# A change to a kernel

A Trainium2 kernel in raw Bass. Each change is traced through the code before it is run; then its result is given, and at the end why.

## The inputs

From the reference program:

~~~python
kernel_name = 'mk_gnn_resnorm_d1_gnn_r8_1375a5'
_drawn_inputs = setup_inputs
def setup_inputs(seed: int=0):
    np.random.seed(seed)
    _w = jnp.asarray
    def _rec_inputs():
        import jax
        import jax.numpy as jnp
        _gk = jax.random.key(seed)
        x = -0.000202 + 1 * jax.random.normal(jax.random.fold_in(_gk, 1), (6250, 128), jnp.float32)
        _s = jax.random.randint(jax.random.fold_in(_gk, 2), (50000,), 0, 6250, jnp.int32)
        _d = jax.random.randint(jax.random.fold_in(_gk, 3), (50000,), 0, 6250, jnp.int32)
        _loop = jnp.arange(6250, dtype=jnp.int32)
        src = jnp.concatenate([_s, _d, _loop])
        dst = jnp.concatenate([_d, _s, _loop])
        _o = jnp.argsort(dst, stable=True)
        src = src[_o]
        dst = dst[_o]
        edge_type_40 = jax.random.randint(jax.random.fold_in(_gk, 13), (106250,), 0, 40, jnp.int32)
        return (x, src, dst, edge_type_40)
    x, src, dst, edge_type_40 = _rec_inputs()
    def _L0_gnn_setup():
        import jax, jax.numpy as jnp
        import numpy as np
        N, E, D, R = (6250, 200000, 128, 40)
        DIFFUSION_STEPS = 1
        key = jax.random.key(seed)
        ks = jax.random.split(key, 8)
        return {'h': jax.random.normal(ks[0], (N, D), dtype=jnp.float32), 'rFeatures': jax.random.normal(ks[1], (R, D), dtype=jnp.float32), 'relation_weights': jax.random.normal(ks[2], (R, D, D), dtype=jnp.float32) * (1.0 / np.sqrt(D)), 'loop_weight': jax.random.normal(ks[3], (D, D), dtype=jnp.float32) * (1.0 / np.sqrt(D)), 'norm': jax.random.uniform(ks[4], (N, 1), dtype=jnp.float32), 'edge_src': jax.random.randint(ks[5], (E,), 0, N, dtype=jnp.int32), 'edge_dst': jax.random.randint(ks[6], (E,), 0, N, dtype=jnp.int32), 'edge_type': jax.random.randint(ks[7], (E,), 0, R, dtype=jnp.int32)}
    _L0_gnn_all = _L0_gnn_setup()
    _L0_gnn_in = {k: v for k, v in _L0_gnn_all.items() if k in ('rFeatures', 'relation_weights', 'loop_weight')}
    del _L0_gnn_all
    return {'x': x, 'src': src, 'dst': dst, 'edge_type_40': edge_type_40, 'L0_gnn_rFeatures': _L0_gnn_in['rFeatures'], 'L0_gnn_relation_weights': _L0_gnn_in['relation_weights'], 'L0_gnn_loop_weight': _L0_gnn_in['loop_weight']}
def setup_inputs(seed=0):
    import zlib
    import numpy as np
    out = dict(_drawn_inputs(seed))
    spreads = {}
    factors = {}
    for name, (base, spread) in spreads.items():
        noise = np.random.default_rng([zlib.crc32(name.encode()), seed]).standard_normal(out[name].shape)
        drawn = base * np.exp(spread * noise) if base else spread * noise
        out[name] = jnp.asarray(drawn.astype(out[name].dtype))
    for name, factor in factors.items():
        out[name] = (out[name] * factor).astype(out[name].dtype)
    return out
~~~

## The kernel

This version passes the check below. Parts that the changes do not touch are left out, as marked.

~~~python
from contextlib import ExitStack
import concourse.bass as bass
from concourse import mybir
ALU = mybir.AluOpType
AX = mybir.AxisListType
F32 = mybir.dt.float32
BF16 = mybir.dt.bfloat16
FP16 = mybir.dt.float16
I32 = mybir.dt.int32
F32R = mybir.dt.float32r
P = 128
N, E, D, R = 6250, 106250, 128, 40
EPS = 1e-05
BANK = 512
BLOCK = P
BLOCKS = -(-N // BLOCK)
LAST_ROWS = N - (BLOCKS - 1) * BLOCK
TPB = 17
TILES = BLOCKS * TPB
FULL = E // P
REST = E - FULL * P
assert TILES * P >= E
WIN = 12
COLS = R + 1
SEGS = 4
SEG = BLOCK + WIN
AHEAD = 5
COLS_T = TILES + TPB
POS = 20
POS_LOAD = 4
ROUND_SHIFT = 10
ROUND_MULT = -(-(1 << ROUND_SHIFT) // SEGS)
assert all(b * ROUND_MULT >> ROUND_SHIFT == b // SEGS for b in range(BLOCKS + 1))
HOTS = 9
HALF = 8
HALVES = [range(0, HALF), range(HALF, TPB)]
BANKS = 6
REUSE = 5
assert AHEAD >= REUSE
PAIR = 2
assert HALF % PAIR == 0
SAFE = 10
SUMS_FROM = 13
SUMS_LATE = 12
LAST_LATE = 8
LAST_SUMS_FROM = 11
LAST_SHARE = 3
FIN_LAST_AT = 10
FIN_AT, DEG_AT = 8, 16
LN_STEPS = 9
W_LOAD = 5
W_LOADS = R // W_LOAD + 1
CHECKS = 7
CLEARS = range(0, 1), range(1, 2)
USED = -(-E // P)
RAW = 2 * TPB
GROUPS = -(-TPB // 2)
LAST = BLOCKS - 1
FREE_W = 25
G_NODES = 448
G_CHUNKS = BLOCKS * BLOCK // G_NODES
G_RELS = 4
G_GROUPS = R // G_RELS
G_SETUP = 2
G_STEPS = 3 + R + 3 * G_CHUNKS
assert G_CHUNKS * G_NODES == BLOCKS * BLOCK and G_GROUPS * G_RELS == R
PARTS = 2
assert USED > LAST * TPB + SUMS_FROM and R % W_LOAD == 0 and FREE_W % W_LOAD == 0
def bank_of(k):
    return k % BANKS
assert all(bank_of(k) != bank_of(n % TPB) for k in range(TPB) for n in range(k + 1, k + REUSE))
def hot_of(k):
    return HOTS - 1 if k == TPB - 1 else k % (HOTS - 1)
def build(nc, x, src_main, src_rest, dst_main, dst_rest, type_main, type_rest, r_features, relation_w, loop_w, out):
    with ExitStack() as ctx:
        def sb(name, shape, dt):
            return ctx.enter_context(nc.sbuf_tensor(name, shape, dt))
        def psum(name, shape, dt=F32):
            return ctx.enter_context(nc.psum_tensor(name, shape, dt))
        def sem(name):
            return ctx.enter_context(nc.semaphore(name))
        w = sb("w", [P, COLS, D], F32)
        loop = sb("loop", [P, D], F32)
        ident = sb("ident", [P, P], F32)
        ones = sb("ones", [P, P], F32)
        src = sb("src", [P, COLS_T], I32)
        dst_f = sb("dst_f", [P, COLS_T], F32)
        typ_f = sb("typ_f", [P, COLS_T], F32)
        rel_f = sb("rel_f", [P, COLS_T], F32)
        key_f = sb("key_f", [P, COLS_T], F32)
        pos = sb("pos", [1, BLOCKS * POS], I32)
        iota = sb("iota", [P, R * WIN], FP16)
        ring = sb("ring", [P, COLS, SEGS * SEG], F32)
        def pieces(flat):
            at = 0
            while True:
                cols = yield (flat[:, at - cols:at] if at else None)
                at += cols
                assert at <= flat.shape[1]
        def pieces_in(flat):
            made = pieces(flat)
            next(made)
            return made.send
        piece = pieces_in(w[:, 0:FREE_W, :].rearrange("p r d -> p (r d)"))
        dst, typ = (piece(COLS_T).bitcast(I32) for _ in range(2))
        head, head_next, head_seg, head_off, head_gap, blk_i, rounds, pos_2d = (
            piece(POS)[0:BLOCKS].bitcast(I32) for _ in range(8))
        after = piece(TILES)
        iota_i = piece(R * WIN).bitcast(I32)
# ... lines 110 to 114 left out
        piece = pieces_in(ring[:].rearrange("p r n -> p (r n)"))
        g_agg, g_cnt = piece(BLOCKS * BLOCK), piece(BLOCKS * BLOCK)
        g_rows, g_rows_t, g_msg, g_type = (piece(P) for _ in range(4))
        g_hot, g_mask, g_from = piece(G_NODES), piece(R), piece(G_CHUNKS)
        g_src = sb("g_src", [P, 1], I32)
        raw = sb("raw", [P, RAW, D], F32)
        rows = sb("rows", [P, TPB, PARTS, D], F32R)
        hot = sb("hot", [P, HOTS, R * WIN], F32R)
        hot_node = sb("hot_node", [P, TPB, WIN], BF16)
        hot_type = sb("hot_type", [P, TPB, P], BF16)
        cnt_last = sb("cnt_last", [P, LAST_ROWS], F32)
        agg_sb = sb("agg_sb", [P, BLOCK], F32)
        cnt_sb = sb("cnt_sb", [P, BLOCK], F32)
        deg = sb("deg", [P, 1], F32)
# ... lines 129 to 131 left out
        norm = sb("norm", [P, 1], F32)
        h_sb = sb("h_sb", [P, D], F32)
        x_blk = sb("x_blk", [P, D], F32)
        y_sb = sb("y_sb", [P, D], F32)
        y_sum = sb("y_sum", [P, 1], F32)
        y_mid = sb("y_mid", [P, D], F32)
        y_sq = sb("y_sq", [P, D], F32)
        rstd = sb("rstd", [P, 1], F32)
        out_sb = sb("out_sb", [P, D], F32)
        banks = [psum(f"win_ps{b}", [P, BANK]) for b in range(BANKS)]
        win_ps = [b[:, 0:COLS * WIN].rearrange("p (r n) -> p r n", n=WIN) for b in banks]
        agg_ps = psum("agg_ps", [P, BLOCK])
        fin_ps = psum("fin_ps", [P, D + 1])
# ... lines 145 to 157 left out
        loop_done = sem("loop_done")
        padded = sem("padded")
        iota_done = sem("iota_done")
        const_done = sem("const_done")
        zeros_done = sem("zeros_done")
        types_padded = sem("types_padded")
        high_done = sem("high_done")
        low_done = sem("low_done")
        meta = sem("meta")
        lo_spread = sem("lo_spread")
        pos_done = sem("pos_done")
        pos_ready = sem("pos_ready")
        ring_zero = sem("ring_zero")
# ... lines 171 to 179 left out
        g_parts = sem("g_parts")
        gathered = [sem(f"gathered{k}") for k in range(TPB)]
        types_ready = sem("types_ready")
        hot_ready = sem("hot_ready")
        tile_done = sem("tile_done")
# ... lines 185 to 195 left out
        last_counted = sem("last_counted")
        def at_least(eng, s, v):
            if not isinstance(v, int) or v > 0:
                eng.wait_ge(s, v)
        def known(i, low):
            return not isinstance(i, int) or i >= low
        def known_less(i, high):
            return not isinstance(i, int) or i < high
        def seg_start(eng, block):
            if isinstance(block, int):
                return block % SEGS * SEG
            return eng.snap((block % SEGS) * SEG, min_val=0, max_val=(SEGS - 1) * SEG)
        def clear_ring(copy, segs):
            for s in segs:
                copy(ring[:, :, s * SEG:s * SEG + WIN], zeros[:])
                ins = copy(ring[:, :, s * SEG + BLOCK:(s + 1) * SEG], zeros[:])
            ins.then_inc(ring_zero, 1)
        def tiles_of(i):
            return min(TPB, USED - i * TPB) if isinstance(i, int) else TPB
        def group_of(t):
            return t // TPB * GROUPS + t % TPB // 2
        def pair_ahead(i, k):
            j = k // 2 + 1
            return (i, j) if j < GROUPS else (i + 1, 0)
        def pair_rows(i, j):
            n = min(2 * j + 2, tiles_of(i)) - 2 * j
            at = slice(2 * j, 2 * j + n)
            if isinstance(i, int):
                start = i % 2 * TPB + 2 * j
                return at, raw[:, start:start + n]
            start = (i % 2) * TPB + 2 * j
            return at, raw[:, bass.ds(start, n)]
        def window(eng, regs, i, k):
            if k % POS_LOAD == 0:
                n = min(POS_LOAD, TPB - k)
                at = i * POS + k
                eng.load(regs[k:k + n], pos[0:1, at:at + n] if isinstance(i, int) else pos[0:1, bass.ds(at, n)])
            return eng.snap(regs[k], min_val=0, max_val=SEGS * SEG - WIN)
        def path(eng, in_order, in_general):
            eng.wait_ge(path_known, 1)
            which = eng.alloc_register(f"path_{eng.engine.name}")
            eng.load(which, general[0:1, 0:1])
            with eng.If_eq(which, 0):
                in_order()
            with eng.Else():
                in_general()
        def g_tiles(tile):
            def loop_on(eng):
                tile(0)
                with eng.Fori(1, TILES) as t:
                    tile(t)
            return loop_on
        def column(t):
            return slice(t, t + 1) if isinstance(t, int) else bass.ds(t, 1)
        def nodes(c):
            return slice(c * BLOCK, (c + 1) * BLOCK) if isinstance(c, int) else bass.ds(c * BLOCK, BLOCK)
        def g_finish(eng, step):
            step(3, False, False, False, True)
            with eng.Fori(4, BLOCKS + 1) as i:
                step(i, False, False, False, True)
            for i in range(BLOCKS + 1, BLOCKS + 3):
                step(i, False, False, False, True)
        block = ctx.enter_context(nc.Block())
        @block.sync
        def _(sp):
            sp.dma_start(src[:, 0:TPB], src_main[:, 0:TPB]).then_inc(first_src_loaded, 16)
            for t, main in ((dst, dst_main), (typ, type_main)):
                sp.dma_start(t[:, 0:FULL], main).then_inc(edges_loaded, 16)
            sp.wait_ge(padded, 1)
            for t, rest in ((dst, dst_rest), (typ, type_rest)):
                sp.dma_start(t[0:REST, FULL:FULL + 1], rest).then_inc(edges_loaded, 16)
            sp.dma_start(src[:, TPB:FULL], src_main[:, TPB:FULL]).then_inc(src_loaded, 16)
            sp.dma_start(src[0:REST, FULL:FULL + 1], src_rest).then_inc(src_loaded, 16)
            sp.dma_start(loop[:], loop_w).then_inc(loop_loaded, 16)
            sp.dma_start(x_blk[:], x[0:P, :]).then_inc(x_blk_loaded, 16)
            sp.wait_ge(const_done, 1)
            sp.dma_start(w[0:R, R, :], r_features).then_inc(w_loaded, 16)
            sp.wait_ge(pos_done, 1)
            sp.dma_start(pos[:].rearrange("o (b k) -> o b k", k=POS)[:, :, 0:TPB], pos_2d[:, 0:TPB]).then_inc(pos_ready, 16)
            w_v = relation_w.rearrange("r d f -> d r f")
            for r in range(FREE_W, R, W_LOAD):
                sp.dma_start(w[:, r:r + W_LOAD, :], w_v[:, r:r + W_LOAD]).then_inc(w_loaded, 16)
            sp.wait_ge(pos_ready, 16)
            for r in range(0, FREE_W, W_LOAD):
                sp.dma_start(w[:, r:r + W_LOAD, :], w_v[:, r:r + W_LOAD]).then_inc(w_loaded, 16)
            sp.wait_ge(src_loaded, 2 * 16)
            def in_order():
                pass
            def g_load(t):
                if not isinstance(t, int):
                    sp.wait_ge(g_step, t * G_STEPS + G_SETUP)
                sp.dma_start(g_src[:], src[:, column(t)]).then_inc(g_idx, 16)
            path(sp, in_order, lambda: g_tiles(g_load)(sp))
        @block.gpsimd
        def _(pool):
            nc.gpsimd.memset(src[:, FULL:], 0)
            nc.gpsimd.memset(typ[:, FULL:], 0)
            nc.gpsimd.memset(dst[:, FULL:], N).then_inc(padded, 1)
# ... lines 294 to 299 left out
            nc.gpsimd.iota(blk_i, pattern=[[0, POS]], base=0, channel_multiplier=1).then_inc(iota_done, 1)
            pool.wait_ge(const_done, 1)
            nc.gpsimd.affine_select(out=ident[:], in_=ident[:], compare_op=ALU.not_equal, fill=1.0, base=0,
                                    pattern=[[-1, P]], channel_multiplier=1).then_inc(const_done, 1)
            def gather(t):
                i, k = divmod(t, TPB)
                if i:
                    pool.wait_ge(gathered[k], i * 16)
                if t >= RAW:
                    pool.wait_ge(low_done, group_of(t - RAW) + 1)
                n = min(P, E - t * P)
                pool.indirect_dma_start(
                    raw[0:n, t % RAW], None, x, bass.IndirectOffsetOnAxis(ap=src[0:n, t:t + 1], axis=0)).then_inc(
                        gathered[k], 16)
            pool.wait_ge(first_src_loaded, 16)
            for t in range(TPB):
                gather(t)
            def in_order():
                pool.wait_ge(src_loaded, 2 * 16)
                for t in range(TPB, USED):
                    gather(t)
            def g_gather():
                pool.indirect_dma_start(g_rows, None, x, bass.IndirectOffsetOnAxis(ap=g_src[:], axis=0)).then_inc(
                    g_gathered, 16)
            def in_general():
                for k in range(TPB):
                    pool.wait_ge(gathered[k], 16)
                pool.wait_ge(g_step, G_SETUP)
                pool.wait_ge(g_idx, 16)
                g_gather()
                want, then = (pool.alloc_register(f"g_want{n}") for n in range(2))
                pool.reg_mov(then, 2 * 16)
                with pool.Fori(1, TILES):
                    pool.reg_mov(want, then)
                    pool.wait_ge(g_idx, want)
                    pool.reg_add(then, want, 16)
                    g_gather()
            path(pool, in_order, in_general)
        @block.scalar
        def _(act):
# ... lines 340 to 343 left out
                    "(b k) -> b k", k=TPB)).then_inc(heads_loaded, 16)
                act.dma_start(t[whole_blocks:whole_blocks + 1, 0:more], dst_main[
                    0:1, skip + whole_blocks * TPB:FULL]).then_inc(heads_loaded, 16)
                act.dma_start(t[whole_blocks:whole_blocks + 1, more:more + 1], dst_rest[0:1, :]).then_inc(heads_loaded, 16)
            act.wait_ge(zeros_done, 1)
            clear_ring(nc.scalar.copy, CLEARS[1])
            def high(i, j):
                at, whole = pair_rows(i, j)
                for k in range(at.start, at.stop):
                    act.wait_ge(gathered[k], (i + 1) * 16)
                nc.scalar.copy(rows[:, at, 0], whole).then_inc(high_done, 1)
            regs = [act.alloc_register(f"act_pos{k}") for k in range(TPB)]
            def step(i, tiles, sums, late, fin):
                if tiles and isinstance(i, int):
                    act.wait_ge(pos_ready, 16)
                for k in range(TPB):
                    if tiles and k < tiles_of(i):
                        t = i * TPB + k
                        if k % 2 == 0:
                            ahead, j = pair_ahead(i, k)
                            if known_less(ahead, BLOCKS) and 2 * j < tiles_of(ahead):
                                high(ahead, j)
                        if k == 0:
                            if isinstance(i, int) and i == 0:
                                act.wait_ge(ring_zero, len(CLEARS))
                            if known(i, 1):
                                act.wait_ge(cleared, i)
                        start = window(act, regs, i, k)
                        act.wait_ge(tile_done, t + 1)
                        at_least(act, copied, t)
                        nc.scalar.copy(ring[:, :, bass.ds(start + 1, WIN - 1)],
                                       win_ps[bank_of(k)][:, :, 1:WIN]).then_inc(copied, 1)
                    if late and k == 8:
                        c = i - 2
                        if known(i, 3):
                            act.wait_ge(merged, i - 2)
                        at_least(act, fin_done, c)
                        if not tiles or not known(i, 3):
                            act.wait_ge(copied, min(i * TPB, USED))
                            act.wait_ge(added, min(i * TPB, USED))
                        s = seg_start(act, c)
                        nc.scalar.copy(cnt_sb[:], ring[:, R, bass.ds(s, BLOCK)] if not isinstance(s, int) else
                                       ring[:, R, s:s + BLOCK]).then_inc(agg_ready, 1)
                    if late and k == (SUMS_LATE - 1 if known_less(i, LAST) else LAST_LATE):
                        act.wait_ge(sums_done, i - 1)
                        nc.scalar.copy(agg_sb[:], agg_ps[:]).then_inc(agg_ready, 1)
                    if fin:
                        c = i - 3
                        if k == 5:
                            act.wait_ge(ln, c * LN_STEPS + 1)
                            nc.scalar.sqrt(deg_root[:], deg[:]).then_inc(rooted, 1)
                        if k == 10 and known_less(i, BLOCKS + 2):
                            act.wait_ge(ln, c * LN_STEPS + 4)
                            nxt = x[(c + 1) * P:min((c + 2) * P, N), :] if isinstance(c, int) else x[
                                bass.ds((c + 1) * P, P), :]
                            act.dma_start(x_blk[0:nxt.shape[0], :], nxt).then_inc(x_blk_loaded, 16)
                        if k == 12:
                            act.wait_ge(ln, c * LN_STEPS + 7)
                            nc.scalar.sqrt(var_root[:], var_eps[:]).then_inc(rooted, 1)
                        if k == 16:
                            act.wait_ge(ln, (c + 1) * LN_STEPS)
                            to = out[c * P:min((c + 1) * P, N), :] if isinstance(c, int) else out[bass.ds(c * P, P), :]
                            act.dma_start(to, out_sb[0:to.shape[0], :]).then_inc(stored, 16)
            def g_turn(t):
                act.wait_ge(g_turned, t + 1)
                nc.scalar.copy(g_rows_t, g_turn_ps).then_inc(g_copied, 1)
            def g_finish_step(i, tiles, sums, late, fin):
                c = i - 3
                act.wait_ge(g_step, G_SETUP + TILES * G_STEPS)
                at_least(act, fin_done, c)
                nc.scalar.copy(cnt_sb[:], g_cnt[:, nodes(c)]).then_inc(agg_ready, 1)
                act.wait_ge(sums_done, c + 1)
                nc.scalar.copy(agg_sb[:], agg_ps[:]).then_inc(agg_ready, 1)
                step(i, tiles, sums, late, fin)
            def in_general():
                g_tiles(g_turn)(act)
                g_finish(act, g_finish_step)
            def root_of_degree(c):
                act.wait_ge(ln, c * LN_STEPS + 1)
                nc.scalar.sqrt(deg_root[:], deg[:]).then_inc(rooted, 1)
            def next_x(c):
                n = min(P, N - (c + 1) * P)
                act.wait_ge(ln, c * LN_STEPS + 4)
                act.dma_start(x_blk[0:n, :], x[(c + 1) * P:(c + 1) * P + n, :]).then_inc(x_blk_loaded, 16)
            def root_and_store(c):
                n = min(P, N - c * P)
                act.wait_ge(ln, c * LN_STEPS + 7)
                nc.scalar.sqrt(var_root[:], var_eps[:]).then_inc(rooted, 1)
                act.wait_ge(ln, (c + 1) * LN_STEPS)
                act.dma_start(out[c * P:c * P + n, :], out_sb[0:n, :]).then_inc(stored, 16)
            def drain():
                s = seg_start(act, LAST - 1)
                act.wait_ge(merged, LAST - 1)
                act.wait_ge(fin_done, LAST - 1)
                nc.scalar.copy(cnt_sb[:], ring[:, R, s:s + BLOCK]).then_inc(agg_ready, 1)
                root_of_degree(LAST - 2)
                act.wait_ge(merged, LAST)
                s = seg_start(act, LAST)
                nc.scalar.copy(cnt_last[:], ring[:, R, s:s + LAST_ROWS]).then_inc(agg_ready, 1)
                next_x(LAST - 2)
                root_and_store(LAST - 2)
                act.wait_ge(sums_done, LAST)
                nc.scalar.copy(agg_sb[:], agg_ps[:]).then_inc(agg_ready, 1)
                root_of_degree(LAST - 1)
                next_x(LAST - 1)
                root_and_store(LAST - 1)
                root_of_degree(LAST)
                act.wait_ge(sums_done, LAST + 1)
                nc.scalar.copy(agg_sb[:, 0:LAST_ROWS], last_agg_ps).then_inc(agg_ready, 1)
                root_and_store(LAST)
            def in_order():
                high(0, 0)
                run(act, step)
                drain()
            path(act, in_order, in_general)
            act.wait_ge(stored, BLOCKS * 16)
        @block.vector
        def _(dve):
            done = [0]
            def chain(ins):
                done[0] += 1
                ins.then_inc(meta, 1)
                dve.wait_ge(meta, done[0])
# ... lines 467 to 498 left out
            nc.vector.tensor_reduce(worst[0:BLOCKS, 4:5], rounds[:, tiles], AX.X, ALU.max)
            nc.vector.tensor_reduce(worst[0:BLOCKS, 5:6], rounds[:, tiles], AX.X, ALU.min)
            chain(nc.vector.tensor_reduce(worst[0:BLOCKS, 6:7], rounds[:, SAFE:TPB], AX.X, ALU.min))
            for n, (op, limit) in enumerate(((ALU.is_lt, 0), (ALU.is_gt, 0), (ALU.is_gt, WIN - 1), (ALU.is_gt, WIN - 1),
                                             (ALU.is_gt, 1), (ALU.is_lt, -1), (ALU.is_lt, 0))):
                ins = nc.vector.tensor_scalar(broken[:, n:n + 1], worst[:, n:n + 1], float(limit), None, op)
            ins.then_inc(broken_done, 1)
            dve.wait_ge(broken_summed, 1)
            chain(nc.vector.reduce_sum(broken_sum[:], broken_ps, AX.X))
            nc.vector.tensor_copy(general[0:1, 0:1], broken_sum[:]).then_inc(path_known, 1)
            nc.vector.scalar_tensor_tensor(out=head_off[:, tiles], in0=head_seg[:, tiles], scalar=float(SEG),
                                           in1=head_off[:, tiles], op0=ALU.mult, op1=ALU.add)
            chain(nc.vector.tensor_scalar(rounds[:, tiles], head_seg[:, tiles], float(ROUND_MULT), None, ALU.mult))
            chain(nc.vector.tensor_scalar(rounds[:, tiles], rounds[:, tiles], ROUND_SHIFT, None, ALU.arith_shift_right))
            nc.vector.scalar_tensor_tensor(out=pos_2d[:, tiles], in0=rounds[:, tiles], scalar=-float(SEGS * SEG),
                                           in1=head_off[:, tiles], op0=ALU.mult, op1=ALU.add).then_inc(pos_done, 1)
            dve.wait_ge(const_done, 2)
            dve.wait_ge(loop_loaded, 16)
            nc.vector.tensor_tensor(loop[:], loop[:], ident[:], ALU.add).then_inc(loop_done, 1)
            regs = [dve.alloc_register(f"dve_pos{k}") for k in range(TPB)]
            def low(i, j):
                at, whole = pair_rows(i, j)
                dve.wait_ge(high_done, i * GROUPS + j + 1)
                nc.vector.tensor_tensor(rows[:, at, 1], whole, rows[:, at, 0].bitcast(F32), ALU.subtract).then_inc(low_done, 1)
            def one_hot(t, buffer):
                nc.vector.tensor_scalar(hot[:, buffer], iota[:], key_f[:, column(t)], None, ALU.is_equal).then_inc(
                    hot_ready, 1)
            def one_hot_types(i, h):
                ks, t = HALVES[h], i * TPB + HALVES[h][0]
                n = len(ks)
                ts = slice(t, t + n) if isinstance(t, int) else bass.ds(t, n)
                at = slice(ks[0], ks[0] + n)
                nc.vector.tensor_tensor(
                    hot_node[:, at], iota[:, 0:WIN].unsqueeze(1).to_broadcast([P, n, WIN]),
                    rel_f[:, ts].unsqueeze(2).to_broadcast([P, n, WIN]), ALU.is_equal)
                nc.vector.tensor_tensor(
                    hot_type[:, at, 0:R], iota[:, 0:R].unsqueeze(1).to_broadcast([P, n, R]),
                    typ_f[:, ts].unsqueeze(2).to_broadcast([P, n, R]), ALU.is_equal).then_inc(types_ready, 1)
            def finish(c, k, ps=fin_ps, n=P):
                if k == 3:
                    if ps is fin_ps:
                        dve.wait_ge(fin_done, c + 1)
                    else:
                        dve.wait_ge(last_counted, 1)
                    nc.vector.tensor_scalar(deg[0:n], ps[0:n, D:D + 1], 1.0, None, ALU.max).then_inc(ln, 1)
                if k == 6:
                    dve.wait_ge(rooted, 2 * c + 1)
                    nc.vector.reciprocal(norm[:], deg_root[:]).then_inc(ln, 1)
                if k == 7:
                    dve.wait_ge(ln, c * LN_STEPS + 2)
                    if ps is not fin_ps:
                        dve.wait_ge(fin_done, c + 1)
                    nc.vector.tensor_scalar(h_sb[0:n], ps[0:n, 0:D], norm[0:n], 0.0, ALU.mult, ALU.max).then_inc(ln, 1)
                if k == 8:
                    dve.wait_ge(ln, c * LN_STEPS + 3)
                    dve.wait_ge(x_blk_loaded, (c + 1) * 16)
                    nc.vector.tensor_tensor(y_sb[:], h_sb[:], x_blk[:], ALU.add).then_inc(ln, 1)
                if k == 9:
                    dve.wait_ge(ln, c * LN_STEPS + 4)
                    nc.vector.reduce_sum(y_sum[:], y_sb[:], AX.X).then_inc(ln, 1)
                if k == 10:
                    dve.wait_ge(ln, c * LN_STEPS + 5)
                    nc.vector.tensor_scalar(y_mid[:], y_sb[:], float(D), y_sum[:], ALU.mult, ALU.subtract).then_inc(ln, 1)
                if k == 11:
                    dve.wait_ge(ln, c * LN_STEPS + 6)
                    nc.vector.tensor_tensor_reduce(out=y_sq[:], in0=y_mid[:], in1=y_mid[:], scale=1.0 / D ** 3, scalar=EPS,
                                                   op0=ALU.mult, op1=ALU.add, accum_out=var_eps[:]).then_inc(ln, 1)
                if k == 13:
                    dve.wait_ge(rooted, 2 * c + 2)
                    nc.vector.reciprocal(rstd[:], var_root[:]).then_inc(ln, 1)
                if k == 14:
                    dve.wait_ge(ln, c * LN_STEPS + 8)
                    at_least(dve, stored, c * 16)
                    nc.vector.tensor_scalar(out_sb[:], y_mid[:], rstd[:], 1.0 / D, ALU.mult, ALU.mult).then_inc(ln, 1)
            def merge(i, tiles):
                dve.wait_ge(added, i * TPB + SAFE if tiles else USED)
                if not tiles:
                    dve.wait_ge(copied, USED)
                head, tail = seg_start(dve, i - 1), seg_start(dve, i - 2)
                nc.vector.tensor_tensor(
                    ring[:, :, bass.ds(head, WIN)], ring[:, :, bass.ds(head, WIN)],
                    ring[:, :, bass.ds(tail + BLOCK, WIN)], ALU.add).then_inc(merged, 1)
            def clear(i):
                if known(i, 2):
                    dve.wait_ge(merged, i - 1)
                    dve.wait_ge(sums_done, i - 1)
                    dve.wait_ge(agg_ready, 2 * (i - 2) + 1)
                old = seg_start(dve, i - 2)
                nc.vector.tensor_copy(ring[:, :, bass.ds(old, WIN)], zeros[:])
                nc.vector.tensor_copy(ring[:, :, bass.ds(old + BLOCK, WIN)], zeros[:]).then_inc(cleared, 1)
            def step(i, tiles, sums, late, fin):
                c = i - 3
                for k in range(TPB):
                    if sums and known(i, 2) and k == SAFE:
                        merge(i, tiles)
                    if tiles and k < tiles_of(i):
                        t = i * TPB + k
                        if k % 2 == 0:
                            ahead, j = pair_ahead(i, k)
                            if known_less(ahead, BLOCKS) and 2 * j < tiles_of(ahead):
                                low(ahead, j)
                        if k == 4:
                            one_hot_types(i, 1)
                        if k == 14 and known_less(i, LAST):
                            clear(i)
                        if k == 13 and known_less(i, LAST):
                            one_hot_types(i + 1, 0)
                        if known_less(t + AHEAD, USED):
                            one_hot(t + AHEAD, hot_of((k + AHEAD) % TPB))
                        start = window(dve, regs, i, k)
                        dve.wait_ge(copied, t + 1)
                        at_least(dve, added, t)
                        if k == 0 and known(i, 1):
                            dve.wait_ge(cleared, i)
                        a = ring[:, :, bass.ds(start, 1)]
                        nc.vector.tensor_tensor(a, a, win_ps[bank_of(k)][:, :, 0:1], ALU.add).then_inc(added, 1)
                    if fin:
                        finish(c, k)
            def drain():
                merge(LAST + 1, False)
                for c in range(LAST - 2, LAST):
                    for k in range(TPB):
                        finish(c, k)
                for k in range(TPB):
                    finish(LAST, k, last_fin_ps, LAST_ROWS)
            def in_order():
                one_hot_types(0, 0)
                for t in range(AHEAD):
                    one_hot(t, hot_of(t))
                low(0, 0)
                dve.wait_ge(pos_ready, 16)
                dve.wait_ge(ring_zero, len(CLEARS))
                run(dve, step)
                drain()
            def g_tile(t):
                n = [t * G_STEPS + G_SETUP]
                def then(ins):
                    n[0] = n[0] + 1
                    ins.then_inc(g_step, 1)
                    dve.wait_ge(g_step, n[0])
                then(nc.vector.tensor_scalar(g_mask, iota[:, 0:R], typ_f[:, column(t)], None, ALU.is_equal))
                then(nc.vector.tensor_scalar(g_type, iota[:, 0:P], typ_f[:, column(t)], None, ALU.is_equal))
                then(nc.vector.tensor_scalar(g_from, iota[:, 0:G_CHUNKS], -float(G_NODES), dst_f[:, column(t)], ALU.mult,
                                             ALU.add))
# ... lines 643 to 657 left out
            def in_general():
                dve.wait_ge(pos_ready, 16)
                dve.wait_ge(ring_zero, len(CLEARS))
                nc.vector.memset(g_agg, 0.0).then_inc(g_step, 1)
                nc.vector.memset(g_cnt, 0.0).then_inc(g_step, 1)
                dve.wait_ge(g_step, G_SETUP)
                g_tiles(g_tile)(dve)
                g_finish(dve, step)
            path(dve, in_order, in_general)
        @block.tensor
        def _(pe):
# ... lines 669 to 678 left out
            def tile(i, k):
                t = i * TPB + k
                if k % PAIR == 0:
                    if k in (0, HALF):
                        pe.wait_ge(types_ready, 2 * i + 1 + k // HALF)
                    pair = range(k, min(k + PAIR, tiles_of(i)))
                    last = i * TPB + pair[-1]
                    if known(last, REUSE):
                        pe.wait_ge(added, last - REUSE + 1)
                    else:
                        pe.wait_ge(hot_ready, last + 1)
                    for n in pair:
                        nc.tensor.matmul(banks[bank_of(n)][:, R * WIN:COLS * WIN], hot_type[:, n], hot_node[:, n],
                                         start=True, stop=True)
                if k % 2 == 0:
                    pe.wait_ge(low_done, i * GROUPS + k // 2 + 1)
                for part in range(PARTS):
                    ins = nc.tensor.matmul(banks[bank_of(k)][:, 0:R * WIN], rows[:, k, part, :], hot[:, hot_of(k)],
                                           start=False, stop=(part == PARTS - 1), skip_group_check=True)
                ins.then_inc(tile_done, 1)
            slots = TPB - SUMS_FROM + SUMS_LATE
            late_from = COLS * (TPB - SUMS_FROM) // slots
            def relations(rs, seg):
                for r in rs:
                    ins = nc.tensor.matmul(agg_ps[:], w[:, r, :], ring[:, r, bass.ds(seg, BLOCK)], start=(r == 0),
                                           stop=(r == COLS - 1))
                if COLS - 1 in rs:
                    ins.then_inc(sums_done, 1)
            def slot(n):
                return range(COLS * n // slots, COLS * (n + 1) // slots)
            def late_slot(n):
                left = COLS - late_from
                return range(late_from + left * n // LAST_LATE, late_from + left * (n + 1) // LAST_LATE)
            def finish_sums(c):
                pe.wait_ge(agg_ready, 2 * (c + 1))
                at_least(pe, ln, (c - 1) * LN_STEPS + 3)
                if isinstance(c, int) and c == 0:
                    pe.wait_ge(loop_done, 1)
                nc.tensor.matmul(fin_ps[:, D:D + 1], cnt_sb[:], ones[:, 0:1], start=True, stop=True)
                nc.tensor.matmul(fin_ps[:, 0:D], agg_sb[:], loop[:], start=True, stop=True).then_inc(fin_done, 1)
            def step(i, tiles, sums, late, fin):
                if late:
                    last_seg = seg_start(pe, i - 2)
                if sums:
                    seg = seg_start(pe, i - 1)
                for k in range(TPB):
                    if tiles and k < tiles_of(i):
                        tile(i, k)
                    if fin and k == 2:
                        finish_sums(i - 3)
                    if known_less(i, LAST):
                        if late and k < SUMS_LATE:
                            relations(slot(TPB - SUMS_FROM + k), last_seg)
                        if sums and k == SUMS_FROM:
                            sums_from(i)
                        if sums and k >= SUMS_FROM:
                            relations(slot(k - SUMS_FROM), seg)
                    elif tiles:
                        if k < LAST_LATE:
                            relations(late_slot(k), last_seg)
                        if k == FIN_LAST_AT:
                            finish_sums(i - 2)
                        if k == LAST_SUMS_FROM:
                            sums_from(i)
                        if LAST_SUMS_FROM <= k < tiles_of(i):
                            at = (k - LAST_SUMS_FROM) * LAST_SHARE
                            relations(range(at, at + LAST_SHARE), seg)
            def sums_from(i):
                if known(i, 2):
                    pe.wait_ge(merged, i - 1)
                else:
                    pe.wait_ge(added, i * TPB + SAFE)
                    pe.wait_ge(w_loaded, W_LOADS * 16)
                at_least(pe, agg_ready, 2 * (i - 1))
            def drain():
                done = (tiles_of(LAST) - LAST_SUMS_FROM) * LAST_SHARE
                relations(range(done, COLS), seg_start(pe, LAST - 1))
                seg = seg_start(pe, LAST)
                pe.wait_ge(merged, LAST)
                for r in range(COLS):
                    if r == FIN_AT:
                        pe.wait_ge(agg_ready, 2 * LAST + 1)
                        finish_sums(LAST - 1)
                    if r == DEG_AT:
                        nc.tensor.matmul(last_fin_ps[0:LAST_ROWS, D:D + 1], cnt_last[:], ones[:, 0:1], start=True,
                                         stop=True).then_inc(last_counted, 1)
                    ins = nc.tensor.matmul(last_agg_ps, w[:, r, :], ring[:, r, seg:seg + LAST_ROWS], start=(r == 0),
                                           stop=(r == COLS - 1))
                ins.then_inc(sums_done, 1)
                pe.wait_ge(agg_ready, 2 * LAST + 2)
                nc.tensor.matmul(last_fin_ps[0:LAST_ROWS, 0:D], agg_sb[:, 0:LAST_ROWS], loop[:], start=True,
                                 stop=True).then_inc(fin_done, 1)
# ... lines 771 to 783 left out
            def g_finish_step(i, tiles, sums, late, fin):
                c = i - 3
                pe.wait_ge(g_step, G_SETUP + TILES * G_STEPS)
                at_least(pe, agg_ready, 2 * c)
                nc.tensor.matmul(agg_ps[:], w[:, R, :], g_cnt[:, nodes(c)], start=True, stop=False)
                nc.tensor.matmul(agg_ps[:], ident[:], g_agg[:, nodes(c)], start=False, stop=True).then_inc(sums_done, 1)
                step(i, tiles, sums, late, fin)
            def in_general():
                pe.wait_ge(w_loaded, W_LOADS * 16)
                g_tiles(g_tile)(pe)
                g_finish(pe, g_finish_step)
            def in_order():
                run(pe, step)
                drain()
            path(pe, in_order, in_general)
def run(eng, step):
    for i in range(4):
        step(i, True, i >= 1, i >= 2, i >= 3)
    with eng.Fori(4, LAST) as i:
        step(i, True, True, True, True)
    step(LAST, True, True, True, True)
_OUT = (N, D)
def kernel(x, src, dst, edge_type_40, L0_gnn_rFeatures, L0_gnn_relation_weights, L0_gnn_loop_weight):
    import numpy as np
    import concourse.bacc as bacc
    from concourse.bass_utils import run_bass_kernel_spmd
    nc = bacc.Bacc("TRN2", target_bir_lowering=False, num_devices=1)
    arrays = {"x": np.ascontiguousarray(x)}
    for name, a in (("src", src), ("dst", dst), ("type", edge_type_40)):
        a = np.asarray(a)
        arrays[f"{name}_main"] = np.ascontiguousarray(a[:FULL * P].reshape(FULL, P).T)
# ... lines 815 to 818 left out
    args = [nc.dram_tensor(k, a.shape, mybir.dt.from_np(a.dtype), kind="ExternalInput").ap() for k, a in arrays.items()]
    out = nc.dram_tensor("out", _OUT, F32, kind="ExternalOutput").ap()
# ... lines 821 to 824 left out
~~~

## The check

Each version is built for the chip and then run in the instruction-level simulator with its race detector on. The run must end, and the outputs must be finite and agree with the reference within bounds. A version can fail by a data race, a semaphore race, a deadlock, NaN or inf, wrong values, a read of memory that it has not written, or a refusal by the build. The simulator fills memory that was never written with NaN and refuses most reads of bytes that still belong to an earlier tile. The race detector takes semaphore waits and drains, with what follows from them, as order. Queue order serves between TensorE's matmuls and transposes, except in the row-tile case below; on another engine it does not order a compute instruction's write after an earlier compute instruction's read, whatever the distance. It also counts as data races, when nothing orders them, two engines on one PSUM bank and 32-partition quadrant, reads included; two matmuls from different row tiles of one tiling mode into one bank and quadrant; and two Pool instructions in which different Q7 cores both read or both write the same 16 partitions, the cores being counted from each operand's start partition. A wait on an engine's compute instruction covers its earlier compute instructions. Most reads of SBUF or PSUM bytes last written under another tensor's name are refused, padding included.

## Change 1, to the kernel above

~~~diff
--- before.py
+++ after.py
@@ -55,8 +55,19 @@
 USED = -(-E // P)
 RAW = 2 * TPB
 GROUPS = -(-TPB // 2)
+HIGH_AHEAD = 4
+LOW_AHEAD = 3
 LAST = BLOCKS - 1
 FREE_W = 25
+PLAIN_BLOCKS = 5
+PLAIN = PLAIN_BLOCKS * TPB
+X_PARTS = 125
+X_ROWS = N // X_PARTS
+STAGE = 5
+STAGES = X_ROWS // STAGE
+assert X_PARTS * STAGE * STAGES == N
+STAGE_AT = {0: (2, 5, 8, 11, 14), 1: (2, 5, 8, 11)}
+STAGED_FIRST = 1
 G_NODES = 448
 G_CHUNKS = BLOCKS * BLOCK // G_NODES
 G_RELS = 4
@@ -65,6 +76,7 @@
 G_STEPS = 3 + R + 3 * G_CHUNKS
 assert G_CHUNKS * G_NODES == BLOCKS * BLOCK and G_GROUPS * G_RELS == R
 PARTS = 2
+assert STAGED_FIRST + sum(len(v) for v in STAGE_AT.values()) == STAGES and PLAIN_BLOCKS >= 4
 assert USED > LAST * TPB + SUMS_FROM and R % W_LOAD == 0 and FREE_W % W_LOAD == 0
 def bank_of(k):
     return k % BANKS
@@ -73,6 +85,7 @@
     return HOTS - 1 if k == TPB - 1 else k % (HOTS - 1)
 def build(nc, x, src_main, src_rest, dst_main, dst_rest, type_main, type_rest, r_features, relation_w, loop_w, out):
     with ExitStack() as ctx:
+        x_parts = nc.dram_tensor("x_parts", [N, PARTS * D], F32, kind="Internal").ap()
         def sb(name, shape, dt):
             return ctx.enter_context(nc.sbuf_tensor(name, shape, dt))
         def psum(name, shape, dt=F32):
@@ -119,6 +132,8 @@
         g_src = sb("g_src", [P, 1], I32)
         raw = sb("raw", [P, RAW, D], F32)
         rows = sb("rows", [P, TPB, PARTS, D], F32R)
+        x_in = sb("x_in", [X_PARTS, STAGE, D], F32)
+        x_out = sb("x_out", [X_PARTS, 2, STAGE, PARTS, D], F32R)
         hot = sb("hot", [P, HOTS, R * WIN], F32R)
         hot_node = sb("hot_node", [P, TPB, WIN], BF16)
         hot_type = sb("hot_type", [P, TPB, P], BF16)
@@ -135,7 +150,6 @@
         y_sb = sb("y_sb", [P, D], F32)
         y_sum = sb("y_sum", [P, 1], F32)
         y_mid = sb("y_mid", [P, D], F32)
-        y_sq = sb("y_sq", [P, D], F32)
         rstd = sb("rstd", [P, 1], F32)
         out_sb = sb("out_sb", [P, D], F32)
         banks = [psum(f"win_ps{b}", [P, BANK]) for b in range(BANKS)]
@@ -161,6 +175,10 @@
         const_done = sem("const_done")
         zeros_done = sem("zeros_done")
         types_padded = sem("types_padded")
+        stage_loaded = sem("stage_loaded")
+        stage_high = sem("stage_high")
+        stage_low = sem("stage_low")
+        staged = [sem(f"staged{h}") for h in range(2)]
         high_done = sem("high_done")
         low_done = sem("low_done")
         meta = sem("meta")
@@ -214,9 +232,11 @@
             return min(TPB, USED - i * TPB) if isinstance(i, int) else TPB
         def group_of(t):
             return t // TPB * GROUPS + t % TPB // 2
-        def pair_ahead(i, k):
-            j = k // 2 + 1
-            return (i, j) if j < GROUPS else (i + 1, 0)
+        def pair_ahead(i, k, by):
+            j = k // 2 + by
+            return (i, j) if j < GROUPS else (i + 1, j - GROUPS)
+        def stage_of(i, k):
+            return STAGED_FIRST + sum(len(STAGE_AT[b]) for b in range(i)) + STAGE_AT[i].index(k)
         def pair_rows(i, j):
             n = min(2 * j + 2, tiles_of(i)) - 2 * j
             at = slice(2 * j, 2 * j + n)
@@ -266,6 +286,11 @@
                 sp.dma_start(t[0:REST, FULL:FULL + 1], rest).then_inc(edges_loaded, 16)
             sp.dma_start(src[:, TPB:FULL], src_main[:, TPB:FULL]).then_inc(src_loaded, 16)
             sp.dma_start(src[0:REST, FULL:FULL + 1], src_rest).then_inc(src_loaded, 16)
+            x_v = x.rearrange("(p n) d -> p n d", n=X_ROWS)
+            parts_v = x_parts.rearrange("(p n) (c d) -> p n c d", n=X_ROWS, d=D)
+            def stage_load(n):
+                sp.dma_start(x_in[:], x_v[:, n * STAGE:(n + 1) * STAGE]).then_inc(stage_loaded, 16)
+            stage_load(0)
             sp.dma_start(loop[:], loop_w).then_inc(loop_loaded, 16)
             sp.dma_start(x_blk[:], x[0:P, :]).then_inc(x_blk_loaded, 16)
             sp.wait_ge(const_done, 1)
@@ -280,7 +305,12 @@
                 sp.dma_start(w[:, r:r + W_LOAD, :], w_v[:, r:r + W_LOAD]).then_inc(w_loaded, 16)
             sp.wait_ge(src_loaded, 2 * 16)
             def in_order():
-                pass
+                for n in range(STAGES):
+                    sp.wait_ge(stage_low, n + 1)
+                    if n + 1 < STAGES:
+                        stage_load(n + 1)
+                    sp.dma_start(parts_v[:, n * STAGE:(n + 1) * STAGE], x_out[:, n % 2].bitcast(F32)).then_inc(
+                        staged[n % 2], 16)
             def g_load(t):
                 if not isinstance(t, int):
                     sp.wait_ge(g_step, t * G_STEPS + G_SETUP)
@@ -305,12 +335,20 @@
                 i, k = divmod(t, TPB)
                 if i:
                     pool.wait_ge(gathered[k], i * 16)
+                n = min(P, E - t * P)
+                if t >= PLAIN:
+                    if t == PLAIN:
+                        for h in range(2):
+                            pool.wait_ge(staged[h], len(range(h, STAGES, 2)) * 16)
+                    pool.wait_ge(tile_done, t - TPB + 1)
+                    pool.indirect_dma_start(
+                        rows[0:n, k].rearrange("p c d -> p (c d)").bitcast(F32), None, x_parts,
+                        bass.IndirectOffsetOnAxis(ap=src[0:n, t:t + 1], axis=0)).then_inc(gathered[k], 16)
+                    return
                 if t >= RAW:
                     pool.wait_ge(low_done, group_of(t - RAW) + 1)
-                n = min(P, E - t * P)
                 pool.indirect_dma_start(
-                    raw[0:n, t % RAW], None, x, bass.IndirectOffsetOnAxis(ap=src[0:n, t:t + 1], axis=0)).then_inc(
-                        gathered[k], 16)
+                    raw[:, t % RAW], None, x, bass.IndirectOffsetOnAxis(ap=src[:, t:t + 1], axis=0)).then_inc(gathered[k], 16)
             pool.wait_ge(first_src_loaded, 16)
             for t in range(TPB):
                 gather(t)
@@ -347,6 +385,11 @@
                 act.dma_start(t[whole_blocks:whole_blocks + 1, more:more + 1], dst_rest[0:1, :]).then_inc(heads_loaded, 16)
             act.wait_ge(zeros_done, 1)
             clear_ring(nc.scalar.copy, CLEARS[1])
+            def stage_high_part(n):
+                act.wait_ge(stage_loaded, (n + 1) * 16)
+                if n >= 2:
+                    act.wait_ge(staged[n % 2], n // 2 * 16)
+                nc.scalar.copy(x_out[:, n % 2, :, 0], x_in[:]).then_inc(stage_high, 1)
             def high(i, j):
                 at, whole = pair_rows(i, j)
                 for k in range(at.start, at.stop):
@@ -360,14 +403,16 @@
                     if tiles and k < tiles_of(i):
                         t = i * TPB + k
                         if k % 2 == 0:
-                            ahead, j = pair_ahead(i, k)
-                            if known_less(ahead, BLOCKS) and 2 * j < tiles_of(ahead):
+                            ahead, j = pair_ahead(i, k, HIGH_AHEAD)
+                            if isinstance(ahead, int) and ahead < PLAIN_BLOCKS:
                                 high(ahead, j)
                         if k == 0:
                             if isinstance(i, int) and i == 0:
                                 act.wait_ge(ring_zero, len(CLEARS))
                             if known(i, 1):
                                 act.wait_ge(cleared, i)
+                        if isinstance(i, int) and k in STAGE_AT.get(i, ()):
+                            stage_high_part(stage_of(i, k))
                         start = window(act, regs, i, k)
                         act.wait_ge(tile_done, t + 1)
                         at_least(act, copied, t)
@@ -452,7 +497,10 @@
                 nc.scalar.copy(agg_sb[:, 0:LAST_ROWS], last_agg_ps).then_inc(agg_ready, 1)
                 root_and_store(LAST)
             def in_order():
-                high(0, 0)
+                for n in range(STAGED_FIRST):
+                    stage_high_part(n)
+                for j in range(HIGH_AHEAD):
+                    high(0, j)
                 run(act, step)
                 drain()
             path(act, in_order, in_general)
@@ -516,6 +564,10 @@
             dve.wait_ge(loop_loaded, 16)
             nc.vector.tensor_tensor(loop[:], loop[:], ident[:], ALU.add).then_inc(loop_done, 1)
             regs = [dve.alloc_register(f"dve_pos{k}") for k in range(TPB)]
+            def stage_low_part(n):
+                dve.wait_ge(stage_high, n + 1)
+                nc.vector.tensor_tensor(x_out[:, n % 2, :, 1], x_in[:], x_out[:, n % 2, :, 0].bitcast(F32),
+                                        ALU.subtract).then_inc(stage_low, 1)
             def low(i, j):
                 at, whole = pair_rows(i, j)
                 dve.wait_ge(high_done, i * GROUPS + j + 1)
@@ -561,7 +613,7 @@
                     nc.vector.tensor_scalar(y_mid[:], y_sb[:], float(D), y_sum[:], ALU.mult, ALU.subtract).then_inc(ln, 1)
                 if k == 11:
                     dve.wait_ge(ln, c * LN_STEPS + 6)
-                    nc.vector.tensor_tensor_reduce(out=y_sq[:], in0=y_mid[:], in1=y_mid[:], scale=1.0 / D ** 3, scalar=EPS,
+                    nc.vector.tensor_tensor_reduce(out=h_sb[:], in0=y_mid[:], in1=y_mid[:], scale=1.0 / D ** 3, scalar=EPS,
                                                    op0=ALU.mult, op1=ALU.add, accum_out=var_eps[:]).then_inc(ln, 1)
                 if k == 13:
                     dve.wait_ge(rooted, 2 * c + 2)
@@ -594,8 +646,8 @@
                     if tiles and k < tiles_of(i):
                         t = i * TPB + k
                         if k % 2 == 0:
-                            ahead, j = pair_ahead(i, k)
-                            if known_less(ahead, BLOCKS) and 2 * j < tiles_of(ahead):
+                            ahead, j = pair_ahead(i, k, LOW_AHEAD)
+                            if isinstance(ahead, int) and ahead < PLAIN_BLOCKS:
                                 low(ahead, j)
                         if k == 4:
                             one_hot_types(i, 1)
@@ -605,6 +657,8 @@
                             one_hot_types(i + 1, 0)
                         if known_less(t + AHEAD, USED):
                             one_hot(t + AHEAD, hot_of((k + AHEAD) % TPB))
+                        if isinstance(i, int) and k in STAGE_AT.get(i, ()):
+                            stage_low_part(stage_of(i, k))
                         start = window(dve, regs, i, k)
                         dve.wait_ge(copied, t + 1)
                         at_least(dve, added, t)
@@ -625,7 +679,10 @@
                 one_hot_types(0, 0)
                 for t in range(AHEAD):
                     one_hot(t, hot_of(t))
-                low(0, 0)
+                for n in range(STAGED_FIRST):
+                    stage_low_part(n)
+                for j in range(LOW_AHEAD):
+                    low(0, j)
                 dve.wait_ge(pos_ready, 16)
                 dve.wait_ge(ring_zero, len(CLEARS))
                 run(dve, step)
@@ -690,7 +747,9 @@
                     for n in pair:
                         nc.tensor.matmul(banks[bank_of(n)][:, R * WIN:COLS * WIN], hot_type[:, n], hot_node[:, n],
                                          start=True, stop=True)
-                if k % 2 == 0:
+                if not known_less(i, PLAIN_BLOCKS) or not isinstance(i, int):
+                    pe.wait_ge(gathered[k], (i + 1) * 16)
+                elif k % 2 == 0:
                     pe.wait_ge(low_done, i * GROUPS + k // 2 + 1)
                 for part in range(PARTS):
                     ins = nc.tensor.matmul(banks[bank_of(k)][:, 0:R * WIN], rows[:, k, part, :], hot[:, hot_of(k)],
@@ -797,9 +856,9 @@
                 drain()
             path(pe, in_order, in_general)
 def run(eng, step):
-    for i in range(4):
+    for i in range(PLAIN_BLOCKS):
         step(i, True, i >= 1, i >= 2, i >= 3)
-    with eng.Fori(4, LAST) as i:
+    with eng.Fori(PLAIN_BLOCKS, LAST) as i:
         step(i, True, True, True, True)
     step(LAST, True, True, True, True)
 _OUT = (N, D)
~~~

### Trace

**Step 1, the hunks.**
- Constants: HIGH_AHEAD 4, LOW_AHEAD 3, PLAIN_BLOCKS 5, PLAIN 85, staging sizes.
- `x_parts`: new DRAM tensor [6250, 256] F32.
- `x_in`, `x_out` are added to SBUF; `y_sq` goes.
- Semaphores `stage_loaded`, `stage_high`, `stage_low`, `staged[2]`.
- `pair_ahead` gets a distance; `stage_of` numbers the stages.
- SP: `stage_load(0)` early, a stage loop in `in_order`.
- Pool: tiles from 85 on gather from `x_parts` straight into `rows`; earlier gathers use all 128 partitions.
- ACT and DVE: staging parts, longer lead for `high`/`low`, which stop after block 4.
- `finish` k == 11 writes `h_sb`.
- PE waits on `gathered[k]` from block 5.
- `run` unrolls block 4; the loop starts at 5.

**Step 2, space.** Bytes per partition: w 20992; loop, ident, ones 1536; five COLS_T arrays 5·3400 = 17000; pos 49·20·4 = 3920; iota 960; ring 41·560·4 = 91840; raw 17408; rows 17408; hot 17280; hot_node 408; hot_type 4352; cnt_last 424; agg_sb and cnt_sb 1024; h_sb, x_blk, y_sb, y_mid, out_sb 2560; x_in 2560; x_out 10240. The sum is 209912. The usable space is about 208 KiB (about 212,800 bytes), so about 2,900 bytes remain. `zeros` and some small tensors are declared in left-out lines. As [P, 41, 12] F32, `zeros` would take 1968; around ten narrow tensors take a few hundred more. The total cannot be fully formed, but that estimate fits by a few hundred bytes. This stays a risk.

**Step 3, stage numbering and shapes.** X_ROWS = 50 and STAGES = 10. Stage 0 runs before `run`, 1 to 5 in block 0, 6 to 9 in block 1. 125·50 = 6250, so every row of `x_parts` is written. `parts_v` slices are [125, 5, 2, 128], as is `x_out[:, n % 2]`. Source and destination are both F32 after the bitcast, so SP does not cast.

**Step 4, are `x_in` and `x_out` reused safely?** `stage_high_part(n)` waits for `stage_loaded` (n+1)·16, DVE waits for `stage_high` n+1, and SP waits for `stage_low` n+1 before load n+1. Both reads of `x_in` are therefore over. For `x_out`, n = 2 waits `staged[0]` ≥ 16, n = 3 `staged[1]` ≥ 16, n = 9 `staged[1]` ≥ 64, each being the store of n-2. DVE inherits this through `stage_high`. Stores sharing a semaphore are never both in flight, because store n+2 needs stage_low n+3, behind that wait.

**Step 5, can staging deadlock?** ACT at block 0, k = 2 waits for load 1; SP issues it after stage_low 1, which DVE does before `run`. SP first needs pos_ready, path_known and its source loads; none waits on tile work. At k = 5, `staged[0]` ≥ 16 needs store 0, issued right after load 1. DVE k = 2 needs ACT's stage_high 2, which ACT issues before waiting for tile 2. ACT having finished k = 1 needs only tile_done 2 and copied, not DVE's k = 2. No cycle appears.

**Step 6, the longer lead.** ACT's prelude makes high(0,0..3); k = 0 makes (0,4); k = 10 gives j = 9, so (1,0); k = 16 gives (1,3); block 1, k = 0 gives (1,4). The sequence has no gap, so `i * GROUPS + j + 1` remains true. DVE: 0..2 first, then (0,3) at k = 0, (1,0) at k = 12. Does high(1,0) overwrite rows 0 and 1 while PE reads them? Before k = 10 ACT waited `tile_done` ≥ 10. At k = 16 it writes slots 6 and 7, tile_done ≥ 16. Block 1, k = 0 writes slots 8 and 9 after tile_done 17. `low` follows `high_done`. In block 4, `ahead < PLAIN_BLOCKS` stops both at (4,8), the last group, with one tile.

**Step 7, raw slots.** Gather 34 waits for low_done 1; gather 84 waits for group_of(50)+1 = 27, the end of block 2. The low follows its high, so both readers of the slot are finished. The leading high at tile T needs gather T, which needs low of T-34, far behind. Indices for t < 85 lie inside loaded columns, and full partitions match n = 128.

**Step 8, the direct gather.** At t = 85 Pool waits for `staged[0]` and `staged[1]` ≥ 80, five stores each, so `x_parts` is complete. It then waits for `tile_done` ≥ 69: tile 68 has been multiplied, and PE had waited for its `low_done`, which orders the ACT and DVE writes. Later t = 102 waits tile_done 86. Does PE read too soon? For tile 85, `gathered[0]` ≥ 96 is six gathers; block 48, k = 14 wants 784, which is gather 830. Pool waits for each earlier completion on that semaphore, so counts cannot mix. The last tile has n = 10; the other partitions of slot 14 hold tile 813's finite rows under the same name, as raw formerly kept older rows.

**Step 9, what did PE's dropped `low_done` wait also cover?** Hot data: `added` ≥ last-4 comes after `one_hot(last)` in DVE's order. The bank is freed because DVE waits `copied` before `added`. Types use `types_ready`. For last = 86, added ≥ 82 covers one_hot(86). Nothing else hung on the removed wait.

**Step 10, operands.** The indirect DMA is on Pool, writing 256 F32 per partition with matching rows of `x_parts`. High and low parts were already rounded on write to F32R `x_out`, and a bitcast copy preserves their bits. Whether the builder insists on a particular producer for an F32R matmul operand is not settled by the printed lines; the Trainium skill does not say. DVE's two inputs in `stage_low_part` both begin at partition 0.

**Step 11, `h_sb` as the square's output.** Its reader at k = 8 makes ln reach 9c+4, and k = 11 waits for 9c+6. The next write at k = 7 of c+1 waits 9(c+1)+2, past the square. The last block writes only 106 partitions of `h_sb`; the rest holds finite squares and feeds unstored rows. `finish` in drain keeps the same waits.

**Step 12, block 4 unrolled and the general path.** With i = 4, `seg_start` gives ints as for i = 3; merge uses head 420 and tail 280; `cleared` ≥ 4 and `copied` keep their formulas. `Fori(5, 48)` then continues. Symbolic `ahead` fails `isinstance`, so no high is emitted there. On the general path only load 0 runs, with nobody using `x_in`.

**Step 13, weighing.** The riskiest new access is the gather into `rows` at t = 85; `pool.wait_ge(tile_done, t - TPB + 1)` with both `staged` waits closes it. No race, cycle or wrong index was found. What remains is the tight SBUF total and the F32R producer question. The forecast is a pass.

Verdict before the run: it passes the check (chance of passing: 80 in 100).

### Result

The version passed the check. It also gave the right result on a Trainium2 chip.

## Why change 1 passed

A near version was refused by the build:

~~~text
AssertionError: ran out of SBUF while allocating tensor out_sb (dt.float32[128, 128]); need 512B, have 412B (base=228932, top=229344)
  line 879, in kernel: build(nc, *args, out)
  line 155, in build: out_sb = sb("out_sb", [P, D], F32)
  line 90, in sb: return ctx.enter_context(nc.sbuf_tensor(name, shape, dt))
~~~

From that version to this one:

~~~diff
--- before.py
+++ after.py
@@ -151,5 +151,4 @@
         y_sum = sb("y_sum", [P, 1], F32)
         y_mid = sb("y_mid", [P, D], F32)
-        y_sq = sb("y_sq", [P, D], F32)
         rstd = sb("rstd", [P, 1], F32)
         out_sb = sb("out_sb", [P, D], F32)
@@ -180,5 +179,5 @@
         stage_high = sem("stage_high")
         stage_low = sem("stage_low")
-        staged = sem("staged")
+        staged = [sem(f"staged{h}") for h in range(2)]
         high_done = sem("high_done")
         low_done = sem("low_done")
@@ -311,5 +310,6 @@
                     if n + 1 < STAGES:
                         stage_load(n + 1)
-                    sp.dma_start(parts_v[:, n * STAGE:(n + 1) * STAGE], x_out[:, n % 2].bitcast(F32)).then_inc(staged, 16)
+                    sp.dma_start(parts_v[:, n * STAGE:(n + 1) * STAGE], x_out[:, n % 2].bitcast(F32)).then_inc(
+                        staged[n % 2], 16)
             def g_load(t):
                 if not isinstance(t, int):
@@ -339,5 +339,6 @@
                 if t >= PLAIN:
                     if t == PLAIN:
-                        pool.wait_ge(staged, STAGES * 16)
+                        for h in range(2):
+                            pool.wait_ge(staged[h], len(range(h, STAGES, 2)) * 16)
                     pool.wait_ge(tile_done, t - TPB + 1)
                     pool.indirect_dma_start(
@@ -388,5 +389,5 @@
                 act.wait_ge(stage_loaded, (n + 1) * 16)
                 if n >= 2:
-                    act.wait_ge(staged, (n - 1) * 16)
+                    act.wait_ge(staged[n % 2], n // 2 * 16)
                 nc.scalar.copy(x_out[:, n % 2, :, 0], x_in[:]).then_inc(stage_high, 1)
             def high(i, j):
@@ -613,5 +614,5 @@
                 if k == 11:
                     dve.wait_ge(ln, c * LN_STEPS + 6)
-                    nc.vector.tensor_tensor_reduce(out=y_sq[:], in0=y_mid[:], in1=y_mid[:], scale=1.0 / D ** 3, scalar=EPS,
+                    nc.vector.tensor_tensor_reduce(out=h_sb[:], in0=y_mid[:], in1=y_mid[:], scale=1.0 / D ** 3, scalar=EPS,
                                                    op0=ALU.mult, op1=ALU.add, accum_out=var_eps[:]).then_inc(ln, 1)
                 if k == 13:
~~~

The build decides this on SBUF space. `x_in` takes 2560 bytes per partition and `x_out` 10240. With `y_sq` kept, the near version had 412 bytes left (229344 - 228932) when `out_sb` needed 512, so the allocator refused it, 100 short. The message states that rule.

This version drops `y_sq` (512 bytes) and sends the unused square to `out=h_sb[:]`. `out_sb` then fits, and about 400 bytes remain after it. The reuse is safe in the code: the add that reads `h_sb` brings `ln` to 9c+4, the square waits for 9c+6, and the next write of `h_sb` waits for 9(c+1)+2.

The near version also used a single `staged`. Its `act.wait_ge(staged, (n - 1) * 16)` could be met at n = 3 by parts of stores 1 and 2 in flight together. The DMA page of the Trainium skill warns of two DMAs sharing one semaphore. The split `staged[n % 2]` removes that; the old form never got past the build, so its failure is not run.

The gather from `x_parts` into `rows` holds by `pool.wait_ge(staged[h], len(range(h, STAGES, 2)) * 16)`, five stores on each semaphore, and by `pool.wait_ge(tile_done, t - TPB + 1)`, which is 69 at tile 85.

The trace in hindsight. The forecast was right. Step 2 weighed the real risk, and step 11 closed the `h_sb` reuse that pays for the space. Recounted: 209912 bytes for the listed tensors, staging waits 16 to 64, `tile_done` 69 at tile 85, `gathered` 784 at tile 830. 

Step 2 guessed the size of `zeros` and the narrow tensors; the message shows 412 bytes free before `out_sb` with `y_sq` still there, so without `y_sq` about 400 remain after `out_sb`, in line with its few hundred. Step 10's doubt about the F32R operand fed by a bitcast DMA is settled by the pass for the checker, and by the chip's right result. Step 4 correctly explained why stores sharing a semaphore never overlap.

To carry over. When a change adds staging buffers to a nearly full SBUF, add up every tensor's bytes per partition against the allocator's top, and for a scratch output moved onto a live buffer check the waits around that buffer's last read and next write. Where two staging stores can be in flight, give each buffer half its own completion semaphore.
